# A change to a kernel

A Trainium2 kernel in Tile for eight cores. Each change is traced through the code before it is run; then its result is given, and at the end why.

## The inputs

From the reference program:

~~~python
kernel_name = 'mk_flamingo_gated_d1_seqx_r4_1186a5'
~~~

The reference program's inputs, by name, type and shape, before any split over the cores:

~~~text
x: bfloat16 [32, 256, 256]
ctx_2048: bfloat16 [32, 77, 512]
g_xattn: bfloat16 [1]
g_ffn: bfloat16 [1]
L0_xattn_Wq: bfloat16 [256, 1024]
L0_xattn_Wkv: bfloat16 [512, 2048]
L0_xattn_null_kv: bfloat16 [2, 64]
L0_xattn_Wout: bfloat16 [1024, 256]
L0_xattn_ln_scale: bfloat16 [256]
L0_xattn_ln_bias: bfloat16 [256]
L0_ffn_Wr: bfloat16 [256, 32]
L0_ffn_br: bfloat16 [32]
L0_ffn_Wg_s: bfloat16 [256, 128]
L0_ffn_bg_s: bfloat16 [128]
L0_ffn_Wu_s: bfloat16 [256, 128]
L0_ffn_bu_s: bfloat16 [128]
L0_ffn_Wd_s: bfloat16 [128, 256]
L0_ffn_bd_s: bfloat16 [256]
L0_ffn_Wg: bfloat16 [32, 256, 128]
L0_ffn_bg: bfloat16 [32, 128]
L0_ffn_Wu: bfloat16 [32, 256, 128]
L0_ffn_bu: bfloat16 [32, 128]
L0_ffn_Wd: bfloat16 [32, 128, 256]
L0_ffn_bd: bfloat16 [32, 256]
~~~

## The kernel

This version passes the check below.

~~~python
import concourse.bass as bass
import concourse.tile as tile
from concourse import mybir
from concourse.kernels.custom_comms.mesh import tile_mesh_allgather_device
BF = mybir.dt.bfloat16
F32 = mybir.dt.float32
ALU = mybir.AluOpType
ACTF = mybir.ActivationFunctionType
AX = mybir.AxisListType
def input_shard_spec():
    ax = ("core_a", "core_b", "hbm")
    return {"x": (ax, None, None), "ctx_2048": (ax, None, None)}
def kernel(tc, ins, outs):
    nc = tc.nc
    ins = {k: v[tuple(slice(None) for _ in v.shape)] for k, v in ins.items()}
    out = outs[0][:, :, :]
    NB, J = 4, 78
    with (
        tc.sbuf_pool(name="per", bufs=1) as per,
        tc.sbuf_pool(name="rot", bufs=2) as rot,
        tc.psum_pool(name="ps", bufs=1) as ps,
        tc.tile_pool(name="dr", bufs=1, space=bass.MemoryType.DRAM) as dr,
    ):
        NBUF = {"w": 3, "a": 2, "x": 1, "y0": 1, "y1": 1}
        rings = {"w": [0, ["w"]], "a": [0, ["a", "y0", "a", "y1", "x"]]}
        marks = set()
        def P(ring, shape, dt, name):
            r = rings[ring]
            tag = r[1][r[0] % len(r[1])]
            r[0] += 1
            return ps.tile(shape, dt, tag=tag, bufs=NBUF[tag], name=name)
        def W(shape, dt=F32, name="w"):
            return P("w", shape, dt, name)
        def A(shape, dt=F32, name="a"):
            return P("a", shape, dt, name)
        cx = per.tile([77, 4, 512], BF, tag="cx", name="cx")
        cv = ins["ctx_2048"].rearrange("b m c -> m b c")
        nc.sync.dma_start(out=cx[:, :, 0:256], in_=cv[:, :, 0:256])
        nc.sync.dma_start(out=cx[:, :, 256:512], in_=cv[:, :, 256:512])
        nkt = per.tile([128, 1], BF, name="nkt")
        nkd = ins["L0_xattn_null_kv"].rearrange("t (d o) -> t d o", o=1)
        nc.scalar.dma_start(out=nkt[0:64, :], in_=nkd[0])
        nc.scalar.dma_start(out=nkt[64:128, :], in_=nkd[0])
        xs = per.tile([128, 8, 256], BF, name="xs")
        xv = ins["x"].rearrange("b (s p) d -> p (b s) d", p=128)
        wkv = per.tile([128, 4, 2048], BF, tag="wkv", name="wkv")
        wkv_d = ins["L0_xattn_Wkv"].rearrange("(k p) f -> p k f", p=128)
        nc.sync.dma_start(out=wkv[:, :, 0:256], in_=wkv_d[:, :, 0:256])
        nc.sync.dma_start(out=xs[:, 0:2], in_=xv[:, 0:2])
        nc.sync.dma_start(out=wkv[:, :, 256:512], in_=wkv_d[:, :, 256:512])
        nc.sync.dma_start(out=wkv[:, :, 512:1024], in_=wkv_d[:, :, 512:1024])
        wq = per.tile([128, 2, 1024], BF, name="wq")
        nc.sync.dma_start(out=wq[:], in_=ins["L0_xattn_Wq"].rearrange("(k p) f -> p k f", p=128))
        V = per.tile([J, NB, 16, 65], BF, name="V")
        nc.gpsimd.memset(V[:, :, :, 64:65], 1.0)
        nvd = ins["L0_xattn_null_kv"][1:2, :].unsqueeze(1).to_broadcast([1, 64, 64])
        nc.sync.dma_start(out=wkv[:, :, 1024:1536], in_=wkv_d[:, :, 1024:1536])
        nc.sync.dma_start(out=wkv[:, :, 1536:2048], in_=wkv_d[:, :, 1536:2048])
        nc.sync.dma_start(out=V[77:78, :, :, 0:64].rearrange("p b h d -> p (b h) d"), in_=nvd)
        nc.sync.dma_start(out=xs[:, 2:8], in_=xv[:, 2:8])
        wo = per.tile([128, 8, 256], BF, name="wo")
        nc.sync.dma_start(out=wo[:], in_=ins["L0_xattn_Wout"].rearrange("(k p) f -> p k f", p=128))
        gg = per.tile([128, 2], BF, name="gg")
        nc.sync.dma_start(out=gg[:, 0:1], in_=ins["g_xattn"].unsqueeze(0).to_broadcast([128, 1]))
        nc.sync.dma_start(out=gg[:, 1:2], in_=ins["g_ffn"].unsqueeze(0).to_broadcast([128, 1]))
        lsb = per.tile([128, 2, 256], BF, name="lsb")
        nc.sync.dma_start(out=lsb[:, 0, :], in_=ins["L0_xattn_ln_scale"].unsqueeze(0).to_broadcast([128, 256]))
        nc.sync.dma_start(out=lsb[:, 1, :], in_=ins["L0_xattn_ln_bias"].unsqueeze(0).to_broadcast([128, 256]))
        brb = per.tile([128, 32], BF, name="brb")
        nc.sync.dma_start(out=brb[:], in_=ins["L0_ffn_br"].unsqueeze(0).to_broadcast([128, 32]))
        wr = per.tile([128, 2, 32], BF, name="wr")
        nc.sync.dma_start(out=wr[:], in_=ins["L0_ffn_Wr"].rearrange("(p k) e -> p k e", k=2))
        bias_n = per.tile([66, 128], BF, name="bias_n")
        nc.sync.dma_start(out=bias_n[0:32, :], in_=ins["L0_ffn_bg"])
        nc.sync.dma_start(out=bias_n[32:33, :], in_=ins["L0_ffn_bg_s"].unsqueeze(0))
        nc.sync.dma_start(out=bias_n[33:65, :], in_=ins["L0_ffn_bu"])
        nc.sync.dma_start(out=bias_n[65:66, :], in_=ins["L0_ffn_bu_s"].unsqueeze(0))
        wg = per.tile([128, 33, 2, 128], BF, name="wg")
        wu = per.tile([128, 33, 2, 128], BF, name="wu")
        wd = per.tile([128, 33, 256], BF, name="wd")
        nc.sync.dma_start(out=wg[:, 32], in_=ins["L0_ffn_Wg_s"].rearrange("(p k) i -> p k i", k=2))
        nc.sync.dma_start(out=wu[:, 32], in_=ins["L0_ffn_Wu_s"].rearrange("(p k) i -> p k i", k=2))
        nc.sync.dma_start(out=wd[:, 32], in_=ins["L0_ffn_Wd_s"])
        bda = per.tile([33, 256], BF, name="bda")
        nc.sync.dma_start(out=bda[0:32, :], in_=ins["L0_ffn_bd"])
        nc.sync.dma_start(out=bda[32:33, :], in_=ins["L0_ffn_bd_s"].unsqueeze(0))
        for s in range(0, 32, 8):
            nc.sync.dma_start(out=wg[:, s:s + 8], in_=ins["L0_ffn_Wg"][s:s + 8].rearrange("e (p k) i -> p e k i", k=2))
            nc.sync.dma_start(out=wu[:, s:s + 8], in_=ins["L0_ffn_Wu"][s:s + 8].rearrange("e (p k) i -> p e k i", k=2))
            nc.sync.dma_start(out=wd[:, s:s + 8], in_=ins["L0_ffn_Wd"][s:s + 8].rearrange("e i h -> i e h"))
        zero = per.tile([128, 512], BF, name="zero")
        nc.vector.memset(zero[:], 0.0)
        warm = W([128, 512], name="warm")
        for _ in range(8):
            nc.tensor.matmul(warm[:], lhsT=zero[:, 0:128], rhs=zero[:], start=True, stop=True)
        ident = per.tile([128, 128], BF, name="ident")
        nc.vector.memset(ident[:], 0.0)
        nc.gpsimd.affine_select(out=ident[:], in_=ident[:], compare_op=ALU.not_equal, fill=1.0,
                                base=0, pattern=[[-1, 128]], channel_multiplier=1)
        mhalf = per.tile([128, 2], F32, name="mhalf")
        nc.vector.memset(mhalf[:], -0.5)
        wT = per.tile([33, 1024], BF, name="wT")
        wdram = dr.tile([32, 1024], BF, name="wdram")
        xnT = per.tile([128, 2, 1024], BF, name="xnT")
        x1 = per.tile([128, 8, 256], F32, name="x1")
        cT = per.tile([128, 4, NB * 77], BF, name="cT")
        kT = per.tile([128, 8, NB, J], BF, name="kT")
        sel = per.tile([128, 8, J], BF, name="sel")
        mwide = per.tile([128, 8, 128], BF, name="mwide")
        bgu = per.tile([128, 66], F32, name="bgu")
        bgh = per.tile([128, 33], F32, name="bgh")
        tg = per.tile([128, 2], F32, name="tg")
        ls2 = per.tile([128, 256], F32, name="ls2")
        lb2 = per.tile([128, 256], F32, name="lb2")
        nc.vector.memset(sel[:], 0.0)
        nc.vector.memset(mwide[:], 0.0)
        nc.vector.memset(wT[32:33, :], 1.0)
        def const1():
            for base in (0, -64):
                nc.gpsimd.affine_select(out=sel[:], in_=sel[:], compare_op=ALU.not_equal, fill=-1.0,
                                        base=base, pattern=[[-1, 8], [0, J]], channel_multiplier=1)
        def const2():
            nc.scalar.activation(out=tg[:], in_=gg[:], func=ACTF.Tanh)
            nc.vector.tensor_scalar(out=ls2[:], in0=lsb[:, 0, :], scalar1=tg[:, 0:1], scalar2=None, op0=ALU.mult)
            nc.vector.tensor_scalar(out=lb2[:], in0=lsb[:, 1, :], scalar1=tg[:, 0:1], scalar2=None, op0=ALU.mult)
        def biasT():
            pb = A([128, 66], BF, name="pb")
            nc.tensor.transpose(out=pb[:], in_=bias_n[:], identity=ident[0:66, 0:66])
            nc.vector.tensor_copy(out=bgu[:], in_=pb[:])
            nc.vector.tensor_scalar(out=bgh[:], in0=pb[:, 0:33], scalar1=0.5, scalar2=None, op0=ALU.mult)
        pows = [None]
        def ln_stats(src, n, eps, tag):
            st = rot.tile([128, n, 6], F32, tag=tag + "st", name="st")
            mv = rot.tile([128, n, 2], F32, tag=tag + "mv", name="mv", bufs=4)
            rs = rot.tile([128, n], F32, tag=tag + "rs", name="rs", bufs=4)
            for i, s in enumerate(src):
                nc.vector.bn_stats(out=st[:, i, :], in_=s)
                nc.vector.bn_aggr(out=mv[:, i, :], in_=st[:, i, :])
            nc.gpsimd.tensor_scalar(out=rs[:], in0=mv[:, :, 1], scalar1=float(eps), scalar2=None, op0=ALU.add)
            pows[0] = nc.gpsimd.tensor_tensor(out=rs[:], in0=rs[:], in1=mhalf[:, 0:n], op=ALU.pow)
            return mv, rs
        def ln1_stats(b):
            mv, rs = ln_stats([xs[:, 2 * b + i, :] for i in range(2)], 2, 1e-5, "l1")
            xn = rot.tile([128, 2, 256], BF, tag="xn", name="xn")
            for i in range(2):
                nc.vector.tensor_scalar(out=xn[:, i, :], in0=xs[:, 2 * b + i, :], scalar1=mv[:, i, 0:1],
                                        scalar2=rs[:, i:i + 1], op0=ALU.subtract, op1=ALU.mult)
            xns[b] = xn
        xns = {}
        def ln1(b):
            xn = xns[b]
            pt = A([128, 2, 256], BF, name="pt")
            for i in range(2):
                for k in range(2):
                    nc.tensor.transpose(out=pt[:, k, i * 128:(i + 1) * 128], in_=xn[:, i, k * 128:(k + 1) * 128],
                                        identity=ident[:])
            nc.vector.tensor_copy(out=xnT[:, :, b * 256:(b + 1) * 256], in_=pt[:])
        def ctxT():
            nc.vector.tensor_copy(out=kT[:, :, :, 77], in_=nkt[:].unsqueeze(2).to_broadcast([128, 8, NB]))
            for kk in range(2):
                pc = W([128, 2, NB, 78], BF, name="pc")
                for k in range(2):
                    for b in range(NB):
                        c0 = (2 * kk + k) * 128
                        nc.tensor.transpose(out=pc[:, k, b, 0:77], in_=cx[:, b, c0:c0 + 128], identity=ident[0:77, 0:77])
                nc.scalar.copy(out=cT[:, 2 * kk:2 * kk + 2].rearrange("p k (b j) -> p (k b) j", j=77),
                               in_=pc[:, :, :, 0:77].rearrange("p k b j -> p (k b) j"))
        def kproj(m):
            pk = W([128, NB, 77], name="pk")
            for k in range(4):
                mm = nc.tensor.matmul(pk[:].rearrange("p b j -> p (b j)"), lhsT=wkv[:, k, m * 128:(m + 1) * 128],
                                 rhs=cT[:, k], start=k == 0, stop=k == 3)
            nc.scalar.copy(out=kT[:, m, :, 0:77], in_=pk[:])
            return mm
        def vproj0(hh):
            pv = W([77, 512], name="pv")
            for k in range(4):
                nc.tensor.matmul(pv[:], lhsT=cT[:, k, 0:77], rhs=wkv[:, k, 1024 + hh * 512:1024 + (hh + 1) * 512],
                                 start=k == 0, stop=k == 3)
            nc.scalar.copy(out=V[0:77, 0, hh * 8:(hh + 1) * 8, 0:64], in_=pv[:].rearrange("p (h d) -> p h d", h=8))
        def vproj(c, hh):
            r0, nr = c * 128, (128, 103)[c]
            pv = W([128, 512], name="pv")
            for k in range(4):
                nc.tensor.matmul(pv[0:nr, :], lhsT=cT[:, k, 77 + r0:77 + r0 + nr],
                                 rhs=wkv[:, k, 1024 + hh * 512:1024 + (hh + 1) * 512], start=k == 0, stop=k == 3)
            vs = rot.tile([128, 512], BF, tag="vs", name="vs")
            nc.scalar.copy(out=vs[0:nr, :], in_=pv[0:nr, :])
            for b in range(1, 4):
                lo, hi = max(r0, (b - 1) * 77), min(r0 + nr, b * 77)
                if lo < hi:
                    nc.sync.dma_start(out=V[lo - (b - 1) * 77:hi - (b - 1) * 77, b, hh * 8:(hh + 1) * 8, 0:64],
                                      in_=vs[lo - r0:hi - r0, :].rearrange("p (h d) -> p h d", h=8))
        qTs = {}
        def qproj(b, j):
            if j == 0:
                qTs[b] = rot.tile([128, 8, 256], BF, tag="qT", name="qT", bufs=3)
            pq = A([128, 2, 256], name="pq")
            for i in range(2):
                m = 2 * j + i
                for k in range(2):
                    nc.tensor.matmul(pq[:, i, :], lhsT=wq[:, k, m * 128:(m + 1) * 128],
                                     rhs=xnT[:, k, b * 256:(b + 1) * 256], start=k == 0, stop=k == 1)
            nc.scalar.mul(out=qTs[b][:, 2 * j:2 * j + 2, :], in_=pq[:], mul=0.125)
        def attn(b):
            for j in range(4):
                qproj(b, j)
                yield
            qT = qTs[b]
            mT = rot.tile([128, 256], BF, tag="mT", name="mT")
            for tt in range(2):
                t = 2 * b + tt
                for q in range(2):
                    ss = [A([128, 4, J], name="s%d" % o) for o in range(2)]
                    for i in range(4):
                        p = 4 * q + i
                        for o in range(2):
                            nc.tensor.matmul(ss[o][:, i, :], lhsT=qT[64 * o:64 * o + 64, p, tt * 128:(tt + 1) * 128],
                                             rhs=kT[64 * o:64 * o + 64, p, b, :], start=True, stop=True)
                    for o in range(2):
                        nc.vector.reduce_max(out=mwide[:, t, 64 * o + 4 * q:64 * o + 4 * q + 4], in_=ss[o][:], axis=AX.X)
                    yield
            pm = A([128, 256], BF, name="pm")
            for tt in range(2):
                nc.tensor.transpose(out=pm[:, tt * 128:(tt + 1) * 128], in_=mwide[:, 2 * b + tt, :], identity=ident[:])
            nc.vector.tensor_copy(out=mT[:], in_=pm[:])
            yield
            eT = rot.tile([J, 8, 2, 256], BF, tag="eT", name="eT")
            for q in range(4):
                ss = [A([J, 512], name="sT%d" % o) for o in range(2)]
                for i in range(2):
                    p = 2 * q + i
                    for o in range(2):
                        nc.tensor.matmul(ss[o][:, i * 256:(i + 1) * 256], lhsT=kT[64 * o:64 * o + 64, p, b, :],
                                         rhs=qT[64 * o:64 * o + 64, p, :], start=True, stop=False)
                    for o in range(2):
                        nc.tensor.matmul(ss[o][:, i * 256:(i + 1) * 256], lhsT=sel[64 * o:64 * o + 64, p, :],
                                         rhs=mT[64 * o:64 * o + 64, :], start=False, stop=True)
                for o in range(2):
                    act_chain(nc.scalar.activation, out=eT[:, 2 * q:2 * q + 2, o, :],
                              in_=ss[o][:].rearrange("p (i t) -> p i t", i=2), func=ACTF.Exp)
            marks.add(b)
            yield
            obs = []
            with tc.issue_after(pows[0].ins):
                for t in (2 * b, 2 * b + 1):
                    nc.gpsimd.tensor_tensor(out=x1[:, t, :], in0=xs[:, t, :], in1=lb2[:], op=ALU.add)
            for tt in range(2):
                ob = rot.tile([128, 16, 64], BF, tag="ob", name="ob")
                obs.append(ob)
                for h0, g in ((0, 6), (6, 6), (12, 4)):
                    po = A([128, g, 65], name="po")
                    for i in range(g):
                        h = h0 + i
                        nc.tensor.matmul(po[:, i, :], lhsT=eT[:, h // 2, h % 2, tt * 128:(tt + 1) * 128],
                                         rhs=V[:, b, h, :], start=True, stop=True)
                    rr = rot.tile([128, g], F32, tag="rr%d" % g, name="rr")
                    nc.vector.reciprocal(out=rr[:], in_=po[:, :, 64])
                    nc.vector.tensor_tensor(out=ob[:, h0:h0 + g, :], in0=po[:, :, 0:64],
                                            in1=rr[:].unsqueeze(2).to_broadcast([128, g, 64]), op=ALU.mult)
                    yield
            oTs = []
            for tt in range(2):
                pt = A([128, 8, 128], BF, name="pt2")
                obf = obs[tt][:].rearrange("p h d -> p (h d)")
                for k in range(8):
                    nc.tensor.transpose(out=pt[:, k, :], in_=obf[:, k * 128:(k + 1) * 128], identity=ident[:])
                oT = rot.tile([128, 8, 128], BF, tag="oT", name="oT")
                nc.scalar.copy(out=oT[:], in_=pt[:])
                oTs.append(oT)
                yield
            x2 = rot.tile([128, 2, 256], BF, tag="x2", name="x2")
            for tt in range(2):
                t = 2 * b + tt
                px = A([128, 256], name="px")
                for k in range(8):
                    nc.tensor.matmul(px[:], lhsT=oTs[tt][:, k, :], rhs=wo[:, k, :], start=k == 0, stop=k == 7)
                mv, rs = ln_stats([px[:]], 1, 1e-6, "lo")
                tmp = rot.tile([128, 256], F32, tag="tmp", name="tmp")
                nc.vector.scalar_tensor_tensor(out=tmp[:], in0=px[:], scalar=mv[:, 0, 0:1], in1=ls2[:],
                                               op0=ALU.subtract, op1=ALU.mult)
                nc.vector.scalar_tensor_tensor(out=x1[:, t, :], in0=tmp[:], scalar=rs[:, 0:1], in1=x1[:, t, :],
                                               op0=ALU.mult, op1=ALU.add)
                yield
            mv, rs = ln_stats([x1[:, 2 * b + i, :] for i in range(2)], 2, 1e-5, "l2")
            for tt in range(2):
                t = 2 * b + tt
                nc.vector.tensor_scalar(out=x2[:, tt, :], in0=x1[:, t, :], scalar1=mv[:, tt, 0:1], scalar2=rs[:, tt:tt + 1],
                                        op0=ALU.subtract, op1=ALU.mult)
            yield
            p2 = A([128, 2, 256], BF, name="p2")
            for tt in range(2):
                for k in range(2):
                    nc.tensor.transpose(out=p2[:, k, tt * 128:(tt + 1) * 128], in_=x2[:, tt, k::2], identity=ident[:])
            nc.vector.tensor_copy(out=x2T[:, :, b * 256:(b + 1) * 256], in_=p2[:])
            yield
            pl = A([128, 2, 32], name="pl")
            for tt in range(2):
                t = 2 * b + tt
                for k in range(2):
                    nc.tensor.matmul(pl[:, tt, :], lhsT=x2T[:, k, t * 128:(t + 1) * 128], rhs=wr[:, k, :],
                                     start=k == 0, stop=k == 1)
            lg = rot.tile([128, 2, 32], F32, tag="lg", name="lg")
            nc.vector.tensor_tensor(out=lg[:], in0=pl[:], in1=brb[:].unsqueeze(1).to_broadcast([128, 2, 32]), op=ALU.add)
            af = rot.tile([128, 2, 32], F32, tag="af", name="af")
            nc.scalar.activation(out=lg[:], in_=lg[:], func=ACTF.Tanh, scale=0.5)
            nc.vector.tensor_scalar(out=af[:], in0=lg[:], scalar1=0.5, scalar2=0.5, op0=ALU.mult, op1=ALU.add)
            m8 = rot.tile([128, 2, 8], F32, tag="m8", name="m8")
            rp = rot.tile([128, 2, 32], F32, tag="rp", name="rp")
            sm = rot.tile([128, 2], F32, tag="sm", name="sm")
            for tt in range(2):
                nc.vector.max(out=m8[:, tt, :], in_=af[:, tt, :])
                nc.vector.match_replace(out=rp[:, tt, :], in_to_replace=m8[:, tt, :], in_values=af[:, tt, :], imm_value=0.0)
            nc.vector.reduce_sum(out=sm[:], in_=m8[:], axis=AX.X)
            nc.vector.tensor_scalar(out=sm[:], in0=sm[:], scalar1=1e-9, scalar2=None, op0=ALU.add)
            nc.vector.reciprocal(out=sm[:], in_=sm[:])
            nc.vector.tensor_tensor(out=af[:], in0=af[:], in1=rp[:], op=ALU.subtract)
            wb = rot.tile([128, 2, 32], BF, tag="wb", name="wb")
            nc.vector.tensor_tensor(out=wb[:], in0=af[:], in1=sm[:].unsqueeze(2).to_broadcast([128, 2, 32]), op=ALU.mult)
            yield
            pw = A([32, 256], BF, name="pw")
            for tt in range(2):
                nc.tensor.transpose(out=pw[:, tt * 128:(tt + 1) * 128], in_=wb[:, tt, :], identity=ident[:])
            nc.vector.tensor_copy(out=wT[0:32, b * 256:(b + 1) * 256], in_=pw[:])
            nc.sync.dma_start(out=wdram[:, b * 256:(b + 1) * 256], in_=wT[0:32, b * 256:(b + 1) * 256])
            yield
        last_act = [None]
        def act_chain(f, **kw):
            if last_act[0] is None:
                r = f(**kw)
            else:
                with tc.issue_after(last_act[0]):
                    r = f(**kw)
            last_act[0] = r.ins
        def ffn(b0, nb):
            T, t0, nt = nb * 256, b0 * 256, nb * 2
            ys = [ps.tile([128, 2, 256], F32, tag="y%d" % i, bufs=1, name="y%d" % i) for i in range(nb)]
            order = [32] + list(range(32))
            def down(e, h, first):
                for t in range(nt):
                    nc.tensor.matmul(ys[t // 2][:, t % 2, :], lhsT=h[:, t * 128:(t + 1) * 128], rhs=wd[:, e, :],
                                     start=first and t % 2 == 0, stop=False, skip_group_check=True)
            pend = []
            for n, e in enumerate(order):
                if e < 32 and e % 4 == 0:
                    wbc = rot.tile([128, 4, 512], BF, tag="wbc", name="wbc", bufs=4)
                    nc.sync.dma_start(out=wbc[:, :, 0:T],
                                      in_=wdram[e:e + 4, t0:t0 + T].unsqueeze(0).to_broadcast([128, 4, T]))
                if nb == 1:
                    gu = W([128, 2, 256], name="gu")
                    g, u = gu[:, 0, :], gu[:, 1, :]
                else:
                    g, u = W([128, 512], name="g")[:], W([128, 512], name="u")[:]
                for w_, p_ in ((wg, g), (wu, u)):
                    for k in range(2):
                        nc.tensor.matmul(p_, lhsT=w_[:, e, k, :], rhs=x2T[:, k, t0:t0 + T],
                                         start=k == 0, stop=k == 1)
                gb = rot.tile([128, 512], BF, tag="gb", name="gb", bufs=3)
                h1 = rot.tile([128, 512], BF, tag="h1", name="h1", bufs=4)
                act_chain(nc.scalar.activation, out=gb[:, 0:T], in_=g, func=ACTF.Silu, bias=bgu[:, e:e + 1])
                nc.vector.scalar_tensor_tensor(out=h1[:, 0:T], in0=u, scalar=bgu[:, 33 + e:34 + e], in1=gb[:, 0:T],
                                               op0=ALU.add, op1=ALU.mult)
                if e < 32:
                    h = rot.tile([128, 512], BF, tag="h", name="h", bufs=5)
                    eng = nc.gpsimd if n % 2 == 0 else nc.vector
                    eng.tensor_tensor(out=h[:, 0:T], in0=h1[:, 0:T], in1=wbc[:, e % 4, 0:T], op=ALU.mult)
                else:
                    h = h1
                pend.append((e, h, n == 0))
                if len(pend) > 3:
                    down(*pend.pop(0))
                yield
            for q in pend:
                down(*q)
            for t in range(nt):
                nc.tensor.matmul(ys[t // 2][:, t % 2, :], lhsT=wT[:, t0 + t * 128:t0 + (t + 1) * 128],
                                 rhs=bda[:], start=False, stop=t % 2 == 1, skip_group_check=True)
            of = rot.tile([128, 4, 256], BF, tag="of", name="of")
            for t in range(nt):
                nc.vector.scalar_tensor_tensor(out=of[:, t, :], in0=ys[t // 2][:, t % 2, :], scalar=tg[:, 1:2],
                                               in1=x1[:, 2 * b0 + t, :], op0=ALU.mult, op1=ALU.add)
            ev = per.tile([128, 8, nt * 256], BF, tag="wkv", name="ev")
            tile_mesh_allgather_device(tc, ev[:], of[:, 0:nt].rearrange("p t d -> p (t d)"), "R P F -> S P R F",
                                       replica_groups=[list(range(8))])
            ov = out.rearrange("(r c) (s p) d -> r p c s d", r=8, p=128)
            for r in range(8):
                nc.sync.dma_start(out=ov[r, :, b0:b0 + nb].rearrange("p c s d -> p (c s) d"),
                                  in_=ev[:, r].rearrange("p (t d) -> p t d", t=nt))
            yield
        def ffn_last(b):
            t0 = b * 256
            ys = [ps.tile([128, 256], F32, tag="y%d" % i, bufs=1, name="yl%d" % i) for i in range(2)]
            hs = rot.tile([128, 256], BF, tag="hs", name="hs", bufs=1)
            hk = [rot.tile([128, 16, 256], BF, tag="eT", name="hk") for _ in range(2)]
            order = [32] + list(range(32))
            def hsel(e):
                return hs[:] if e == 32 else hk[e // 16][:, e % 16, :]
            def down(e, t):
                nc.tensor.matmul(ys[t][:], lhsT=hsel(e)[:, t * 128:(t + 1) * 128], rhs=wd[:, e, :],
                                 start=e == 32, stop=False)
            def finish(t):
                nc.tensor.matmul(ys[t][:], lhsT=wT[:, t0 + t * 128:t0 + (t + 1) * 128], rhs=bda[:], start=False, stop=True)
                of = rot.tile([128, 256], BF, tag="ofl", name="ofl")
                nc.vector.scalar_tensor_tensor(out=of[:], in0=ys[t][:], scalar=tg[:, 1:2], in1=x1[:, 2 * b + t, :],
                                               op0=ALU.mult, op1=ALU.add)
                ev = rot.tile([128, 8, 256], BF, tag="qT", name="evl", bufs=3)
                tile_mesh_allgather_device(tc, ev[:], of[:], "R P F -> S P R F", replica_groups=[list(range(8))])
                ov = out.rearrange("(r c) (s p) d -> c s p r d", r=8, p=128)
                for r in range(0, 8, 2):
                    nc.sync.dma_start(out=ov[b, t, :, r:r + 2], in_=ev[:, r:r + 2])
            pend = []
            for n, e in enumerate(order):
                if e < 32 and e % 4 == 0:
                    wbc = rot.tile([128, 4, 512], BF, tag="wbc", name="wbc", bufs=4)
                    nc.sync.dma_start(out=wbc[:, :, 0:256],
                                      in_=wdram[e:e + 4, t0:t0 + 256].unsqueeze(0).to_broadcast([128, 4, 256]))
                gu = W([128, 2, 256], name="gu")
                for i, w_ in enumerate((wg, wu)):
                    for k in range(2):
                        nc.tensor.matmul(gu[:, i, :], lhsT=w_[:, e, k, :], rhs=x2T[:, k, t0:t0 + 256],
                                         start=k == 0, stop=k == 1)
                gb = rot.tile([128, 512], BF, tag="gb", name="gb", bufs=3)
                act_chain(nc.scalar.activation, out=gb[:, 0:256], in_=gu[:, 0, :], func=ACTF.Silu, bias=bgu[:, e:e + 1])
                h1 = hs if e == 32 else rot.tile([128, 512], BF, tag="h1", name="h1", bufs=4)
                nc.vector.scalar_tensor_tensor(out=h1[:, 0:256], in0=gu[:, 1, :], scalar=bgu[:, 33 + e:34 + e],
                                               in1=gb[:, 0:256], op0=ALU.add, op1=ALU.mult)
                if e < 32:
                    eng = nc.gpsimd if e % 2 == 1 and e < 30 else nc.vector
                    eng.tensor_tensor(out=hsel(e), in0=h1[:, 0:256], in1=wbc[:, e % 4, 0:256], op=ALU.mult)
                pend.append(e)
                if len(pend) > 4:
                    down(pend.pop(0), 0)
                yield
            for e in pend:
                down(e, 0)
            finish(0)
            yield
            for e in order:
                down(e, 1)
            finish(1)
            yield
        def seq(*gens):
            for g in gens:
                yield from g
        def call(f, *a):
            f(*a)
            yield
        def merge(a, b, na, nb_):
            live = [a, b]
            while live:
                for g, n in ((a, na), (b, nb_)):
                    if g in live:
                        for _ in range(n):
                            if next(g, "end") == "end":
                                live.remove(g)
                                break
        def hp(g, off):
            while True:
                with tc.high_priority(off):
                    if next(g, "end") == "end":
                        return
                yield
        def zipped(a, b, na, nb_):
            while True:
                for _ in range(na):
                    if next(a, "end") == "end":
                        return
                take(b, nb_)
        def take(g, n):
            for _ in range(n):
                if next(g, "end") == "end":
                    return
        ctxT()
        kproj(0)
        kproj(1)
        ln1_stats(0)
        const1()
        for m in range(2, 8):
            mm = kproj(m)
            if m == 5:
                with tc.issue_after(mm.ins):
                    ln1(0)
        x2T = per.tile([128, 2, 1024], BF, tag="cx", name="x2T")
        a0, a1, a2, a3 = attn(0), attn(1), attn(2), attn(3)
        fill = seq(call(vproj0, 0), call(ln1_stats, 1), call(vproj0, 1), call(const2), call(ln1, 1), call(vproj, 0, 0),
                   call(ln1_stats, 2), call(vproj, 0, 1), call(ln1, 2), call(biasT), call(ln1_stats, 3),
                   call(vproj, 1, 0), call(vproj, 1, 1), call(ln1, 3))
        take(a0, 4)
        r1 = seq(fill, a1)
        zipped(hp(a0, 150), r1, 1, 1)
        while 1 not in marks:
            take(r1, 1)
        rings["a"] = [0, ["a", "a", "x"]]
        rings["w"] = [0, ["w", "w", "w", "y1"]]
        merge(ffn(0, 1), hp(seq(r1, a2), 150), 3, 4)
        rings["a"] = [0, ["a"]]
        rings["w"] = [0, ["w", "w", "w", "x"]]
        f12 = ffn(1, 2)
        zipped(hp(a3, 150), f12, 1, 1)
        take(f12, 99)
        rings["w"] = [0, ["w", "a", "w", "x", "a", "w"]]
        take(ffn_last(3), 99)
~~~

## The check

Each version is built for the chip and then run in the instruction-level simulator with its race detector on. The run must end, and the outputs must be finite and agree with the reference within bounds. A version can fail by a data race, a semaphore race, a deadlock, NaN or inf, wrong values, a read of memory that it has not written, or a refusal by the build. The simulator fills memory that was never written with NaN and refuses most reads of bytes that still belong to an earlier tile. Tile gives a tile its slot at its first write; tiles of one tag take their slots in the order in which the code first writes them, while other ready work may be reordered; a deadlock over slots is found when the kernel is built. The race detector takes semaphore waits and drains, with what follows from them, as order. Queue order serves between TensorE's matmuls and transposes, except in the row-tile case below; on another engine it does not order a compute instruction's write after an earlier compute instruction's read, whatever the distance. It also counts as data races, when nothing orders them, two engines on one PSUM bank and 32-partition quadrant, reads included; two matmuls from different row tiles of one tiling mode into one bank and quadrant; and two Pool instructions in which different Q7 cores both read or both write the same 16 partitions, the cores being counted from each operand's start partition. A wait on an engine's compute instruction covers its earlier compute instructions. Most reads of SBUF or PSUM bytes last written under another tensor's name are refused, padding included.

## Change 1, to the kernel above

~~~diff
--- before.py
+++ after.py
@@ -21,6 +21,15 @@
         tc.psum_pool(name="ps", bufs=1) as ps,
         tc.tile_pool(name="dr", bufs=1, space=bass.MemoryType.DRAM) as dr,
     ):
+        pel = [None]
+        def MM(*a, **k):
+            r = nc.tensor.matmul(*a, **k)
+            pel[0] = r.ins
+            return r
+        def TR(**k):
+            r = nc.tensor.transpose(**k)
+            pel[0] = r.ins
+            return r
         NBUF = {"w": 3, "a": 2, "x": 1, "y0": 1, "y1": 1}
         rings = {"w": [0, ["w"]], "a": [0, ["a", "y0", "a", "y1", "x"]]}
         marks = set()
@@ -92,7 +101,7 @@
         nc.vector.memset(zero[:], 0.0)
         warm = W([128, 512], name="warm")
         for _ in range(8):
-            nc.tensor.matmul(warm[:], lhsT=zero[:, 0:128], rhs=zero[:], start=True, stop=True)
+            MM(warm[:], lhsT=zero[:, 0:128], rhs=zero[:], start=True, stop=True)
         ident = per.tile([128, 128], BF, name="ident")
         nc.vector.memset(ident[:], 0.0)
         nc.gpsimd.affine_select(out=ident[:], in_=ident[:], compare_op=ALU.not_equal, fill=1.0,
@@ -125,7 +134,7 @@
             nc.vector.tensor_scalar(out=lb2[:], in0=lsb[:, 1, :], scalar1=tg[:, 0:1], scalar2=None, op0=ALU.mult)
         def biasT():
             pb = A([128, 66], BF, name="pb")
-            nc.tensor.transpose(out=pb[:], in_=bias_n[:], identity=ident[0:66, 0:66])
+            TR(out=pb[:], in_=bias_n[:], identity=ident[0:66, 0:66])
             nc.vector.tensor_copy(out=bgu[:], in_=pb[:])
             nc.vector.tensor_scalar(out=bgh[:], in0=pb[:, 0:33], scalar1=0.5, scalar2=None, op0=ALU.mult)
         pows = [None]
@@ -152,7 +161,7 @@
             pt = A([128, 2, 256], BF, name="pt")
             for i in range(2):
                 for k in range(2):
-                    nc.tensor.transpose(out=pt[:, k, i * 128:(i + 1) * 128], in_=xn[:, i, k * 128:(k + 1) * 128],
+                    TR(out=pt[:, k, i * 128:(i + 1) * 128], in_=xn[:, i, k * 128:(k + 1) * 128],
                                         identity=ident[:])
             nc.vector.tensor_copy(out=xnT[:, :, b * 256:(b + 1) * 256], in_=pt[:])
         def ctxT():
@@ -162,27 +171,27 @@
                 for k in range(2):
                     for b in range(NB):
                         c0 = (2 * kk + k) * 128
-                        nc.tensor.transpose(out=pc[:, k, b, 0:77], in_=cx[:, b, c0:c0 + 128], identity=ident[0:77, 0:77])
+                        TR(out=pc[:, k, b, 0:77], in_=cx[:, b, c0:c0 + 128], identity=ident[0:77, 0:77])
                 nc.scalar.copy(out=cT[:, 2 * kk:2 * kk + 2].rearrange("p k (b j) -> p (k b) j", j=77),
                                in_=pc[:, :, :, 0:77].rearrange("p k b j -> p (k b) j"))
         def kproj(m):
             pk = W([128, NB, 77], name="pk")
             for k in range(4):
-                mm = nc.tensor.matmul(pk[:].rearrange("p b j -> p (b j)"), lhsT=wkv[:, k, m * 128:(m + 1) * 128],
+                mm = MM(pk[:].rearrange("p b j -> p (b j)"), lhsT=wkv[:, k, m * 128:(m + 1) * 128],
                                  rhs=cT[:, k], start=k == 0, stop=k == 3)
             nc.scalar.copy(out=kT[:, m, :, 0:77], in_=pk[:])
             return mm
         def vproj0(hh):
             pv = W([77, 512], name="pv")
             for k in range(4):
-                nc.tensor.matmul(pv[:], lhsT=cT[:, k, 0:77], rhs=wkv[:, k, 1024 + hh * 512:1024 + (hh + 1) * 512],
+                MM(pv[:], lhsT=cT[:, k, 0:77], rhs=wkv[:, k, 1024 + hh * 512:1024 + (hh + 1) * 512],
                                  start=k == 0, stop=k == 3)
             nc.scalar.copy(out=V[0:77, 0, hh * 8:(hh + 1) * 8, 0:64], in_=pv[:].rearrange("p (h d) -> p h d", h=8))
         def vproj(c, hh):
             r0, nr = c * 128, (128, 103)[c]
             pv = W([128, 512], name="pv")
             for k in range(4):
-                nc.tensor.matmul(pv[0:nr, :], lhsT=cT[:, k, 77 + r0:77 + r0 + nr],
+                MM(pv[0:nr, :], lhsT=cT[:, k, 77 + r0:77 + r0 + nr],
                                  rhs=wkv[:, k, 1024 + hh * 512:1024 + (hh + 1) * 512], start=k == 0, stop=k == 3)
             vs = rot.tile([128, 512], BF, tag="vs", name="vs")
             nc.scalar.copy(out=vs[0:nr, :], in_=pv[0:nr, :])
@@ -199,7 +208,7 @@
             for i in range(2):
                 m = 2 * j + i
                 for k in range(2):
-                    nc.tensor.matmul(pq[:, i, :], lhsT=wq[:, k, m * 128:(m + 1) * 128],
+                    MM(pq[:, i, :], lhsT=wq[:, k, m * 128:(m + 1) * 128],
                                      rhs=xnT[:, k, b * 256:(b + 1) * 256], start=k == 0, stop=k == 1)
             nc.scalar.mul(out=qTs[b][:, 2 * j:2 * j + 2, :], in_=pq[:], mul=0.125)
         def attn(b):
@@ -215,14 +224,14 @@
                     for i in range(4):
                         p = 4 * q + i
                         for o in range(2):
-                            nc.tensor.matmul(ss[o][:, i, :], lhsT=qT[64 * o:64 * o + 64, p, tt * 128:(tt + 1) * 128],
+                            MM(ss[o][:, i, :], lhsT=qT[64 * o:64 * o + 64, p, tt * 128:(tt + 1) * 128],
                                              rhs=kT[64 * o:64 * o + 64, p, b, :], start=True, stop=True)
                     for o in range(2):
                         nc.vector.reduce_max(out=mwide[:, t, 64 * o + 4 * q:64 * o + 4 * q + 4], in_=ss[o][:], axis=AX.X)
                     yield
             pm = A([128, 256], BF, name="pm")
             for tt in range(2):
-                nc.tensor.transpose(out=pm[:, tt * 128:(tt + 1) * 128], in_=mwide[:, 2 * b + tt, :], identity=ident[:])
+                TR(out=pm[:, tt * 128:(tt + 1) * 128], in_=mwide[:, 2 * b + tt, :], identity=ident[:])
             nc.vector.tensor_copy(out=mT[:], in_=pm[:])
             yield
             eT = rot.tile([J, 8, 2, 256], BF, tag="eT", name="eT")
@@ -231,10 +240,10 @@
                 for i in range(2):
                     p = 2 * q + i
                     for o in range(2):
-                        nc.tensor.matmul(ss[o][:, i * 256:(i + 1) * 256], lhsT=kT[64 * o:64 * o + 64, p, b, :],
+                        MM(ss[o][:, i * 256:(i + 1) * 256], lhsT=kT[64 * o:64 * o + 64, p, b, :],
                                          rhs=qT[64 * o:64 * o + 64, p, :], start=True, stop=False)
                     for o in range(2):
-                        nc.tensor.matmul(ss[o][:, i * 256:(i + 1) * 256], lhsT=sel[64 * o:64 * o + 64, p, :],
+                        MM(ss[o][:, i * 256:(i + 1) * 256], lhsT=sel[64 * o:64 * o + 64, p, :],
                                          rhs=mT[64 * o:64 * o + 64, :], start=False, stop=True)
                 for o in range(2):
                     act_chain(nc.scalar.activation, out=eT[:, 2 * q:2 * q + 2, o, :],
@@ -252,7 +261,7 @@
                     po = A([128, g, 65], name="po")
                     for i in range(g):
                         h = h0 + i
-                        nc.tensor.matmul(po[:, i, :], lhsT=eT[:, h // 2, h % 2, tt * 128:(tt + 1) * 128],
+                        MM(po[:, i, :], lhsT=eT[:, h // 2, h % 2, tt * 128:(tt + 1) * 128],
                                          rhs=V[:, b, h, :], start=True, stop=True)
                     rr = rot.tile([128, g], F32, tag="rr%d" % g, name="rr")
                     nc.vector.reciprocal(out=rr[:], in_=po[:, :, 64])
@@ -264,7 +273,7 @@
                 pt = A([128, 8, 128], BF, name="pt2")
                 obf = obs[tt][:].rearrange("p h d -> p (h d)")
                 for k in range(8):
-                    nc.tensor.transpose(out=pt[:, k, :], in_=obf[:, k * 128:(k + 1) * 128], identity=ident[:])
+                    TR(out=pt[:, k, :], in_=obf[:, k * 128:(k + 1) * 128], identity=ident[:])
                 oT = rot.tile([128, 8, 128], BF, tag="oT", name="oT")
                 nc.scalar.copy(out=oT[:], in_=pt[:])
                 oTs.append(oT)
@@ -274,7 +283,7 @@
                 t = 2 * b + tt
                 px = A([128, 256], name="px")
                 for k in range(8):
-                    nc.tensor.matmul(px[:], lhsT=oTs[tt][:, k, :], rhs=wo[:, k, :], start=k == 0, stop=k == 7)
+                    MM(px[:], lhsT=oTs[tt][:, k, :], rhs=wo[:, k, :], start=k == 0, stop=k == 7)
                 mv, rs = ln_stats([px[:]], 1, 1e-6, "lo")
                 tmp = rot.tile([128, 256], F32, tag="tmp", name="tmp")
                 nc.vector.scalar_tensor_tensor(out=tmp[:], in0=px[:], scalar=mv[:, 0, 0:1], in1=ls2[:],
@@ -291,14 +300,14 @@
             p2 = A([128, 2, 256], BF, name="p2")
             for tt in range(2):
                 for k in range(2):
-                    nc.tensor.transpose(out=p2[:, k, tt * 128:(tt + 1) * 128], in_=x2[:, tt, k::2], identity=ident[:])
+                    TR(out=p2[:, k, tt * 128:(tt + 1) * 128], in_=x2[:, tt, k::2], identity=ident[:])
             nc.vector.tensor_copy(out=x2T[:, :, b * 256:(b + 1) * 256], in_=p2[:])
             yield
             pl = A([128, 2, 32], name="pl")
             for tt in range(2):
                 t = 2 * b + tt
                 for k in range(2):
-                    nc.tensor.matmul(pl[:, tt, :], lhsT=x2T[:, k, t * 128:(t + 1) * 128], rhs=wr[:, k, :],
+                    MM(pl[:, tt, :], lhsT=x2T[:, k, t * 128:(t + 1) * 128], rhs=wr[:, k, :],
                                      start=k == 0, stop=k == 1)
             lg = rot.tile([128, 2, 32], F32, tag="lg", name="lg")
             nc.vector.tensor_tensor(out=lg[:], in0=pl[:], in1=brb[:].unsqueeze(1).to_broadcast([128, 2, 32]), op=ALU.add)
@@ -320,7 +329,7 @@
             yield
             pw = A([32, 256], BF, name="pw")
             for tt in range(2):
-                nc.tensor.transpose(out=pw[:, tt * 128:(tt + 1) * 128], in_=wb[:, tt, :], identity=ident[:])
+                TR(out=pw[:, tt * 128:(tt + 1) * 128], in_=wb[:, tt, :], identity=ident[:])
             nc.vector.tensor_copy(out=wT[0:32, b * 256:(b + 1) * 256], in_=pw[:])
             nc.sync.dma_start(out=wdram[:, b * 256:(b + 1) * 256], in_=wT[0:32, b * 256:(b + 1) * 256])
             yield
@@ -338,7 +347,7 @@
             order = [32] + list(range(32))
             def down(e, h, first):
                 for t in range(nt):
-                    nc.tensor.matmul(ys[t // 2][:, t % 2, :], lhsT=h[:, t * 128:(t + 1) * 128], rhs=wd[:, e, :],
+                    MM(ys[t // 2][:, t % 2, :], lhsT=h[:, t * 128:(t + 1) * 128], rhs=wd[:, e, :],
                                      start=first and t % 2 == 0, stop=False, skip_group_check=True)
             pend = []
             for n, e in enumerate(order):
@@ -353,7 +362,7 @@
                     g, u = W([128, 512], name="g")[:], W([128, 512], name="u")[:]
                 for w_, p_ in ((wg, g), (wu, u)):
                     for k in range(2):
-                        nc.tensor.matmul(p_, lhsT=w_[:, e, k, :], rhs=x2T[:, k, t0:t0 + T],
+                        MM(p_, lhsT=w_[:, e, k, :], rhs=x2T[:, k, t0:t0 + T],
                                          start=k == 0, stop=k == 1)
                 gb = rot.tile([128, 512], BF, tag="gb", name="gb", bufs=3)
                 h1 = rot.tile([128, 512], BF, tag="h1", name="h1", bufs=4)
@@ -373,7 +382,7 @@
             for q in pend:
                 down(*q)
             for t in range(nt):
-                nc.tensor.matmul(ys[t // 2][:, t % 2, :], lhsT=wT[:, t0 + t * 128:t0 + (t + 1) * 128],
+                MM(ys[t // 2][:, t % 2, :], lhsT=wT[:, t0 + t * 128:t0 + (t + 1) * 128],
                                  rhs=bda[:], start=False, stop=t % 2 == 1, skip_group_check=True)
             of = rot.tile([128, 4, 256], BF, tag="of", name="of")
             for t in range(nt):
@@ -396,10 +405,10 @@
             def hsel(e):
                 return hs[:] if e == 32 else hk[e // 16][:, e % 16, :]
             def down(e, t):
-                nc.tensor.matmul(ys[t][:], lhsT=hsel(e)[:, t * 128:(t + 1) * 128], rhs=wd[:, e, :],
+                MM(ys[t][:], lhsT=hsel(e)[:, t * 128:(t + 1) * 128], rhs=wd[:, e, :],
                                  start=e == 32, stop=False)
             def finish(t):
-                nc.tensor.matmul(ys[t][:], lhsT=wT[:, t0 + t * 128:t0 + (t + 1) * 128], rhs=bda[:], start=False, stop=True)
+                MM(ys[t][:], lhsT=wT[:, t0 + t * 128:t0 + (t + 1) * 128], rhs=bda[:], start=False, stop=True)
                 of = rot.tile([128, 256], BF, tag="ofl", name="ofl")
                 nc.vector.scalar_tensor_tensor(out=of[:], in0=ys[t][:], scalar=tg[:, 1:2], in1=x1[:, 2 * b + t, :],
                                                op0=ALU.mult, op1=ALU.add)
@@ -417,7 +426,7 @@
                 gu = W([128, 2, 256], name="gu")
                 for i, w_ in enumerate((wg, wu)):
                     for k in range(2):
-                        nc.tensor.matmul(gu[:, i, :], lhsT=w_[:, e, k, :], rhs=x2T[:, k, t0:t0 + 256],
+                        MM(gu[:, i, :], lhsT=w_[:, e, k, :], rhs=x2T[:, k, t0:t0 + 256],
                                          start=k == 0, stop=k == 1)
                 gb = rot.tile([128, 512], BF, tag="gb", name="gb", bufs=3)
                 act_chain(nc.scalar.activation, out=gb[:, 0:256], in_=gu[:, 0, :], func=ACTF.Silu, bias=bgu[:, e:e + 1])
@@ -482,14 +491,32 @@
                     ln1(0)
         x2T = per.tile([128, 2, 1024], BF, tag="cx", name="x2T")
         a0, a1, a2, a3 = attn(0), attn(1), attn(2), attn(3)
-        fill = seq(call(vproj0, 0), call(ln1_stats, 1), call(vproj0, 1), call(const2), call(ln1, 1), call(vproj, 0, 0),
-                   call(ln1_stats, 2), call(vproj, 0, 1), call(ln1, 2), call(biasT), call(ln1_stats, 3),
-                   call(vproj, 1, 0), call(vproj, 1, 1), call(ln1, 3))
         take(a0, 4)
-        r1 = seq(fill, a1)
-        zipped(hp(a0, 150), r1, 1, 1)
+        h0, h1 = hp(a0, 150), a1
+        fill = [call(vproj0, 0), call(vproj0, 1), call(ln1_stats, 1), call(ln1, 1), call(vproj, 0, 0),
+                call(vproj, 0, 1), call(const2)]
+        for f in fill:
+            take(h0, 1)
+            take(f, 1)
+        for _ in range(4):
+            take(h0, 1)
+            take(h1, 1)
+        take(call(biasT), 1)
+        for _ in range(4):
+            take(h0, 1)
+            take(h1, 1)
+        take(call(vproj, 1, 0), 1)
+        take(h0, 1)
+        take(h1, 1)
+        take(call(vproj, 1, 1), 1)
+        r1 = seq(h1, call(ln1_stats, 2), call(ln1, 2), call(ln1_stats, 3), call(ln1, 3))
         while 1 not in marks:
             take(r1, 1)
+        take(h0, 1)
+        take(r1, 1)
+        take(h0, 1)
+        take(r1, 1)
+        take(h0, 9)
         rings["a"] = [0, ["a", "a", "x"]]
         rings["w"] = [0, ["w", "w", "w", "y1"]]
         merge(ffn(0, 1), hp(seq(r1, a2), 150), 3, 4)
~~~

### Trace

1. The hunks in order:
   - A list `pel` and the wrappers `MM` and `TR` are added; they touch no memory.
   - `warm`, `biasT`, `ln1`, `ctxT`, `kproj`, `vproj0`, `vproj`, `qproj`, `attn`, `ffn` and `ffn_last` call the wrappers in place of `nc.tensor.matmul` and `nc.tensor.transpose`.
   - The last hunk replaces the driver between `take(a0, 4)` and the first `merge`. It alters the order in which `vproj0`, `ln1_stats`, `ln1`, `const2`, `vproj`, `biasT`, `a0` and `a1` are issued. The buffers concerned include `V`, `xnT`, `lb2`, `ls2`, `tg`, `bgu` and `x1`, with PSUM tags `w`, `a`, `y0`, `y1` and `x`.

2. Wrappers. `MM(*a, **k)` passes everything on and returns the instruction, so `mm = MM(...)` in `kproj` still provides `mm.ins` for `tc.issue_after(mm.ins)`. `TR(**k)` takes keywords only. Each caller writes `out=`, `in_=` and `identity=`, so no positional argument arrives. `pel[0]` is stored and never read, so no edge follows from it. The operands are unchanged.

3. New names. `h0, h1 = hp(a0, 150), a1` are locals of `kernel`. `attn` has its own `h0` in `for h0, g in ...`, and `ffn` and `ffn_last` assign their own `h1`. These are locals of other functions, so nothing collides.

4. Yields of `attn(b)`, needed for the order. The four `qproj` calls give yields 1 to 4. The scores (`tt` 2 by `q` 2) give 5 to 8, `mT` gives 9, and the exponentials with `marks.add(b)` give 10. The six `po` groups give 11 to 16 and the `oT` copies 17 and 18. The `px` groups give 19 and 20, the second norm 21, `x2T` 22, the router 23 and `wT` 24. The code between yields 10 and 11 begins with
   `nc.gpsimd.tensor_tensor(out=x1[:, t, :], in0=xs[:, t, :], in1=lb2[:], op=ALU.add)`
   for two values of `t`, and then issues the first `po` group.

5. The fill loop by hand. `take(a0, 4)` leaves `a0` at yield 4. Each trip does `take(h0, 1)` first and `take(f, 1)` second, and one `next` on `hp` makes one `next` on `a0`.
   - Trip 0: `a0` to yield 5, then `vproj0(0)`.
   - Trip 1: yield 6, then `vproj0(1)`.
   - Trip 2: yield 7, then `ln1_stats(1)`.
   - Trip 3: yield 8, then `ln1(1)`.
   - Trip 4: yield 9, then `vproj(0, 0)`.
   - Trip 5: yield 10, then `vproj(0, 1)`.
   - Trip 6: yield 11, then `const2`.

   `call(f)` runs its function on the first `next`, so each item does execute in its own trip.

6. Does every value that `a0` reads by yield 11 have an earlier writer in this order? For `V[:, 0, h, :]`, both `vproj0` halves ran in trips 0 and 1. Row 77 came by DMA, and column 64 was set by `memset` beforehand. `qT`, `kT`, `sel` and `mwide` were all written earlier. `xs[:, 0:2]` was loaded. The remaining operand is `lb2`.

7. Writers of `lb2`. The tile is created by `lb2 = per.tile([128, 256], F32, name="lb2")`, and that call writes nothing. The only write is in `const2`:
   `nc.vector.tensor_scalar(out=lb2[:], in0=lsb[:, 1, :], scalar1=tg[:, 0:1], ...)`.
   `const2` appears once in the new driver, last in `fill`, so it is issued after the `a0` step of trip 6. That step has already issued two Pool adds that read all 256 columns of `lb2`, for `t` = 0 and 1. In code order the read comes before the first write.

8. Could something else put the write first? `hp` uses `tc.high_priority(150)`, which moves `a0` earlier and not later. The surrounding `tc.issue_after(pows[0].ins)` orders the adds after the `pow` of `ln1_stats(1)`, which does not write `lb2`. Dependencies are tracked from the access history in the order traced. A later write to bytes already read becomes a write-after-read, so `const2` waits for the adds instead of feeding them. No order among ready work makes these reads see the product.

9. Comparison with the earlier order, to test the count. There `zipped(hp(a0, 150), r1, 1, 1)` ran yield 5 with `vproj0(0)`, 6 with `ln1_stats(1)`, 7 with `vproj0(1)` and 8 with `const2`. The yield-11 adds came three steps after the write. The new list moves `const2` three places later, to index 6, one step beyond its use. The count of step 5 agrees with a passing original.

10. What the adds meet. `lb2` is in `per` under its own default tag, and no earlier tile of that name has data. The bytes are unwritten when the adds read them. Were the run allowed on, NaN would spread to `x1[:, 0:2]` and the output, but the read itself is met first.

11. The remaining driver. After the seven trips, `h0` advances to 15, 19 and 20, and `h1` to 4, 8 and 9. `ls2` is first read at yield 19, after `const2`, so it is safe. `a1` starts after `ln1(1)`, so `xnT` columns 256 to 511 are written. Its `V[:, 1]` needs rows 0 to 76 of chunk `c` = 0, done in trips 4 and 5.

12. The `while 1 not in marks` loop takes one step, yield 10 of `a1`. Two interleaved steps bring `h0` to 22, and `take(h0, 9)` ends it through 23 and 24. `x2T` and `wT` for `b` = 0 are therefore issued before `ffn(0, 1)`. `biasT` came earlier, so `bgu` is written. `ln1_stats(2)`, `ln1(2)`, `ln1_stats(3)` and `ln1(3)` follow `a1` inside `r1`, and `seq(r1, a2)` puts them before `a2`. `vproj(1, *)` precedes the first use of `V[:, 2]` and `V[:, 3]`. No second fault shows.

13. Weighing. The read of `lb2` ahead of its only writer is fixed by code order and holds on every schedule. It should precede any later symptom such as NaN in an output. The way the builder handles a read of a tile without a write is not printed, so a refusal at build is a lesser possibility. The forecast is a failure by a read of memory never written.

Verdict before the run: it reads memory that it has not written, or goes out of bounds (chance of passing: 3 in 100).

### Result

The version read memory that it had not written, or went out of bounds.

~~~text
concourse.bass_interp.WorkerFailure: Worker process crashed during simulation: 1 (exit code 1), 2 (exit code 1), 3 (exit code 1), 4 (exit code 1), 5 (exit code 1), 6 (exit code 1), 7 (exit code 1), 8 (exit code 1)
Worker 1 raised RuntimeError: Attempt to read data for sbuf tensor lb2_193 (id: 36) accessed memory that's uninitialized
(The other workers' errors are in this exception's `raised`, and on stderr.)
~~~

## Trying a fix

Steps 5 to 8 already found this fault. The message's `lb2_193` is the tile `lb2`: trip 6 takes `a0` to yield 11, whose Pool adds read it, before `call(const2)`, last in `fill`, makes its only write. A repair can issue `const2` by trip 5.

~~~diff
--- before.py
+++ after.py
@@ -495,5 +495,5 @@
         h0, h1 = hp(a0, 150), a1
         fill = [call(vproj0, 0), call(vproj0, 1), call(ln1_stats, 1), call(ln1, 1), call(vproj, 0, 0),
-                call(vproj, 0, 1), call(const2)]
+                call(const2), call(vproj, 0, 1)]
         for f in fill:
             take(h0, 1)
~~~

`const2` now runs in trip 5, after yield 10 and before the adds of trip 6, so they depend on its write of `lb2`; `ls2` and `tg` are written then too. `fill` keeps seven entries, so all later yield counts stand. `vproj(0, 1)` moves to trip 6, still ahead of `a1`'s first read of `V[:, 1]`, and the order of the `w` tiles is unchanged. What remains is a second fault hidden by the early stop, such as a slot or race problem in the new driver; none was found. Chance of passing: 89 in 100.

The patched version passed the check.

The run confirms that `lb2` is no longer read before it is written and that nothing behind that fault fails the check; the patched version was not run on a chip. The patch cures the fault: the two adds now depend on a write traced before them. It gives up only the place of `const2` at the end of `fill`, and issues `vproj(0, 1)` one trip later. Any earlier index in `fill` would also put the write first.

## Why change 1 failed

Most reads of memory that has not been written are refused, the Pool adds' read of `lb2` among them. That rule comes from the stated check; the order of read and write comes from the code. Tile orders accesses as they are traced, so a write traced after a read can only wait for it.

Before the change the fourth place of `call(const2)` in `fill`, index 3, protected the adds: the write was issued three `a0` steps ahead of them.

A chip would be harmed too: the adds would take stale SBUF bytes into `x1[:, 0:2]`, hence into `out` (not run).

The trace in hindsight. The forecast was right. Step 5 decided it, by running the fill loop by hand to trip 6, and step 7 by finding the single writer.

Step 1 is false in a detail: the last hunk is said to replace the driver "between `take(a0, 4)` and the first `merge`", but it also removes `fill = seq(...)`, which stood before `take(a0, 4)`. The finding does not rest on that.

The first result settles step 13's doubt whether the builder would refuse first: the simulator ran and stopped at the read. Step 10's spread of NaN was not run. Step 12 found no second fault, and the patched version passed, which agrees with it.

To carry over. When a change reorders hand-interleaved generators that issue instructions, count for each moved producer the trip in which it is issued and the trip of its first reader, including which of the two is stepped first within a trip.
